# Graph attention followed by a top-2 mixture-of-experts feed-forward layer

A Trainium2 kernel in raw Bass, and a series of changes to it. Each change is traced through the code, then its result is given.

The kernel runs attention over token tiles, routes each token to two of `E` experts, and runs the expert feed-forward in blocks of 128 rows. Five engine programs (`sp`, `pool`, `act`, `pe`, `dve`) run side by side and are ordered only by named semaphores, whose waits count tiles, blocks or other steps. `pipeline` unrolls the first and last steps in Python and runs the middle ones in a `Fori` loop, where the step number is a register. The vector engine builds `tables` and `table8`, from which the other engines load block rows, weight slots and semaphore counts. Expert weights sit in two slots as high and low parts, and `split_lo` counts the low parts that the Pool engine has made.

## The inputs

The reference program's inputs, by name, type and shape:

~~~text
x: float32 [1354, 256]
adj: float32 [1354, 1354]
L0_gnn_Wq: float32 [256, 256]
L0_gnn_bq: float32 [256]
L0_gnn_Wk: float32 [256, 256]
L0_gnn_bk: float32 [256]
L0_gnn_Wv: float32 [256, 256]
L0_gnn_bv: float32 [256]
L0_ffn_router_w: float32 [256, 8]
L0_ffn_router_b: float32 [8]
L0_ffn_w1: float32 [8, 256, 512]
L0_ffn_b1: float32 [8, 512]
L0_ffn_wg: float32 [8, 512, 512]
L0_ffn_bg: float32 [8, 512]
L0_ffn_wv: float32 [8, 512, 512]
L0_ffn_bv: float32 [8, 512]
L0_ffn_w2: float32 [8, 512, 256]
L0_ffn_b2: float32 [8, 256]
~~~

## The kernel

This version passes the check below. Parts that the changes do not touch are left out, as marked.

~~~python
from contextlib import ExitStack
import concourse.bass as bass
from concourse import mybir
P = 128
ALU = mybir.AluOpType
ACT = mybir.ActivationFunctionType
AX_X = mybir.AxisListType.X
F32 = mybir.dt.float32
F32R = mybir.dt.float32r
BF16 = mybir.dt.bfloat16
I32 = mybir.dt.int32
U32 = mybir.dt.uint32
EPS = 1e-5
BANK = 512
def known(t, n):
    return not isinstance(t, int) or 0 <= t < n
def wait(eng, sem, value):
    if not isinstance(value, int) or value > 0:
        eng.wait_ge(sem, value)
def wait_apart(eng, passed, *waits):
    for sem, value in waits:
        wait(eng, sem, value)
    if any(not isinstance(value, int) for _, value in waits):
        eng.sem_inc(passed)
def pipeline(eng, step, first, last, total):
    for s in range(first):
        step(s)
    with eng.Fori(first, last) as s:
        step(s)
    for s in range(last, total):
        step(s)
def attention_then_top2_experts(
    nc, x, adj, Wq, bq, Wk, bk, Wv, bv, router_w, router_b, w1, b1, wg, bg, wv, bvv, w2, b2, out
):
    N, D = x.shape
    E, _, H = w1.shape
    TOPK = 2
    TILES = -(-N // P)
    LAST = N - (TILES - 1) * P
    KD, KH = D // P, H // P
    REGION = TILES * P + P
    BLOCKS = (TOPK * N + E - 1 + E * (P - 1)) // P
    SLOTS = 2
    SIZES = [KD * H, KH * H, KH * H, KH * D]
    AT = [sum(SIZES[:i]) for i in range(4)]
    W_SIZE = sum(SIZES)
    B_SIZES = [H, H, H, D]
    B_AT = [sum(B_SIZES[:i]) for i in range(4)]
    B_SIZE = sum(B_SIZES)
    B_SLOTS = 3
    COLS = [H, H, H, D]
    CHUNKS = [(c, min(BANK, N - c)) for c in range(0, N, BANK)]
    PER = BANK // P
    GROUPS = [(g, min(PER, TILES - g)) for g in range(0, TILES, PER)]
    SCALE = float(D) ** -0.5
    def width(t):
        return LAST if isinstance(t, int) and t == TILES - 1 else P
    def span(t, n):
        return slice(t * P, t * P + n) if isinstance(t, int) else bass.ds(t * P, n)
    with ExitStack() as ctx:
        def sem(name):
            return ctx.enter_context(nc.semaphore(name))
        def at(row, i):
            return row[:, i:i + 1] if isinstance(i, int) else row[:, bass.ds(i, 1)]
        def tile_of(buf, i, n):
            return (buf[:n, i, :] if isinstance(i, int) else
                    buf[:n, bass.ds(i, 1), :].rearrange("p a n -> p (a n)"))
        base, top = -(-nc.sbuf_base // 32) * 32, nc.sbuf_usable_end
        class Area:
            def __init__(self, at, end):
                self.at, self.end = at, end
            def place(self, name, shape, dt=F32):
                size = 2 if dt == BF16 else 4
                for s in shape[1:]:
                    size *= s
                t = nc.alloc_sbuf_tensor_at(name, shape, dt, offset=self.at)
                self.at += -(-size // 32) * 32
                assert self.at <= self.end, (name, self.at, self.end)
                return t
        SLOT_BYTES = 2 * W_SIZE * 4
# ... lines 81 to 174 left out
        ps = ctx.enter_context(nc.psum_tensor("ps", [P, 8, BANK], F32))
        flat = ps[:, :, :].rearrange("p b n -> p (b n)")
        xs = nc.dram_tensor("expert_rows", [E * REGION, D], F32, kind="Internal").ap()
        biases = nc.dram_tensor("biases", [E, B_SIZE], F32, kind="Internal").ap()
        ys = nc.dram_tensor("expert_out", [BLOCKS * P, D], F32, kind="Internal").ap()
# ... lines 180 to 222 left out
        def r32(ap):
            return ap.bitcast(F32)
        PASSES = ((1, 0), (0, 1), (0, 0))
# ... lines 226 to 228 left out
        def _(sp):
            def load_small(dst, src):
                n_small[0] += 16
                with nc.allow_non_contiguous_dma("biases"):
                    sp.dma_start(dst, src).then_inc(small_in, 16)
            def load_adj(t):
                n = width(t)
                sp.dma_start(adj_sb[:n, :], adj[span(t, n), :]).then_inc(adj_in, 16)
# ... lines 237 to 255 left out
            def ahead(s):
                if known(s + 1, TILES):
                    wait(sp, logits_done, s + 1)
                    load_adj(s + 1)
            pipeline(sp, ahead, 0, TILES - 2, TILES)
            sp.wait_ge(ends_done, 1)
            for e in range(E):
                row = sp.value_load(table8[0:1, 0, e:e + 1], min_val=0, max_val=E * REGION - P)
                sp.dma_start(xs[bass.ds(row, P), :], zeros[:, :]).then_inc(padded, 16)
            sp.wait_ge(padded, 16 * E)
            sp.wait_ge(rows_done, 1)
            sp.wait_ge(scattered, 16 * TOPK * TILES)
            def rows(s):
                if known(s + 3, BLOCKS):
                    wait(sp, bT_mm, s + 3)
                    row = sp.value_load(at(tables[0:1, 0, :], s + 3), min_val=0, max_val=E * REGION - P)
                    sp.dma_start(xblk[:, :], xs[bass.ds(row, P), :]).then_inc(rows_in, 16)
                if known(s - 2, BLOCKS):
                    wait(sp, y_sum, s - 1)
                    sp.dma_start(ys[span(s - 2, P), :], ysum[:, :]).then_inc(y_out, 16)
            for s in range(-3, 0):
                rows(s)
# ... lines 278 to 287 left out
        def _(pool):
# ... lines 289 to 291 left out
            nc.gpsimd.memset(zeros[:, :], 0.0).then_inc(consts, 1)
            pool.wait_ge(zeros_set, 2)
            nc.gpsimd.affine_select(out=ident[:, :], in_=ident[:, :], compare_op=ALU.not_equal, fill=1.0,
                                    base=0, pattern=[[-1, P]], channel_multiplier=1).then_inc(consts, 1)
            nc.gpsimd.affine_select(out=tri[:, :], in_=tri[:, :], compare_op=ALU.is_gt, fill=0.0,
                                    base=0, pattern=[[1, P]], channel_multiplier=-1).then_inc(consts, 1)
            nc.gpsimd.iota(iota8[:, :], pattern=[[1, E]], base=0, channel_multiplier=0,
                           allow_small_or_imprecise_dtypes=True).then_inc(iotas, 1)
            nc.gpsimd.iota(region_base[:, :], pattern=[[REGION, E]], base=0, channel_multiplier=0,
                           allow_small_or_imprecise_dtypes=True).then_inc(iotas, 1)
            nc.gpsimd.iota(thresholds[:, :, :], pattern=[[0, E], [P, TILES]], base=0, channel_multiplier=0,
# ... lines 303 to 305 left out
            nc.gpsimd.memset(up_to[:, :, :], 1.0).then_inc(zeros_set, 1)
            pool.wait_ge(zeros_set, 3)
            nc.gpsimd.affine_select(out=up_to[:, :, :], in_=up_to[:, :, :], compare_op=ALU.is_ge, fill=0.0,
                                    base=0, pattern=[[1, E], [-1, E]], channel_multiplier=0).then_inc(iotas, 1)
            def matrix(e, p, s):
                w = tile_of(weights[:, :, 2 * AT[p]:2 * (AT[p] + SIZES[p])], e % SLOTS, P)
                return w.rearrange("p (k s n) -> p k s n", s=2, n=COLS[p])[:, :, s, :]
            def staging(p):
                return staged[:, AT[p]:AT[p] + SIZES[p]].rearrange("p (k n) -> p k n", n=COLS[p])
            def source(e, p):
                w = (w1, wg, wv, w2)[p]
                w = w[e] if isinstance(e, int) else w[bass.ds(e, 1), :, :].rearrange("a k n -> (a k) n")
                return w.rearrange("(k p) n -> p k n", p=P)
            def load_hi(e, p):
                pool.dma_start(matrix(e, p, 0), source(e, p)).then_inc(hi_in[p], 16)
            def make_lo(e, p):
                if isinstance(e, int) and e == 0:
                    pool.wait_ge(first_in[p], 16)
                else:
                    pool.wait_ge(staged_in[p], 16 * e)
                pool.wait_ge(hi_in[p], 16 * (e + 1))
                nc.gpsimd.tensor_tensor(matrix(e, p, 1), staging(p), r32(matrix(e, p, 0)), ALU.subtract
                                        ).then_inc(split_lo, 1)
            def load_next(e, p):
                if isinstance(e, int) and e == E - 1:
                    return
                wait_apart(pool, pool_passed, (split_lo, 4 * e + p + 1))
                pool.dma_start(staging(p), source(e + 1, p)).then_inc(staged_in[p], 16)
            def load_bias(e):
                src = biases[e:e + 1, :] if isinstance(e, int) else biases[bass.ds(e, 1), :]
                pool.dma_start(tile_of(bias, e % B_SLOTS, P), src.broadcast_to([P, B_SIZE])).then_inc(bias_in, 16)
            for p in range(4):
                load_hi(0, p)
            pool.wait_ge(bias_rows_in, 64)
            for e in range(B_SLOTS):
                if e:
                    pool.wait_ge(bias_in, 16 * e)
                load_bias(e)
            for p in range(4):
                make_lo(0, p)
            for t in range(TILES):
                n = width(t)
                pool.wait_ge(posi_done, t + 1)
                for k in range(TOPK):
                    pool.indirect_dma_start(
                        out=xs, out_offset=bass.IndirectOffsetOnAxis(ap=posi_all[:n, t, k:k + 1], axis=0),
                        in_=xn2_all[:n, t, :], in_offset=None).then_inc(scattered, 16)
            pool.wait_ge(router_mm, TILES)
            pool.wait_ge(tables_done, 1)
            pool.wait_ge(rows_in, 16)
            for p in range(4):
                load_hi(1, p)
                pool.dma_start(staging(p), source(1, p)).then_inc(staged_in[p], 16)
            for p in range(4):
                make_lo(1, p)
                load_next(1, p)
            def expert(e):
                done = pool.value_load(at(table8[0:1, 1, :], e), min_val=1, max_val=BLOCKS)
                used = (h_mm, g_mm, u_mm, y_mm)
                for p in range(2):
                    wait_apart(pool, pool_passed, (used[p], done))
                    load_hi(e, p)
                make_lo(e, 0)
                load_next(e, 0)
                wait_apart(pool, pool_passed, (used[2], done))
                load_hi(e, 2)
                for p in (1, 2):
                    make_lo(e, p)
                    load_next(e, p)
                wait_apart(pool, pool_passed, (used[3], done))
                load_hi(e, 3)
                if not isinstance(e, int):
                    wait_apart(pool, pool_passed, (y_sum, done), (bias_in, 16 * (e + 1)))
                    load_bias(e + 1)
                make_lo(e, 3)
                load_next(e, 3)
            with pool.Fori(SLOTS, E - 1) as e:
                expert(e)
            expert(E - 1)
            pool.wait_ge(y_out, 16 * BLOCKS)
            for k in range(TOPK):
                for t in range(TILES):
                    n = width(t)
                    pool.indirect_dma_start(
                        out=picked[:n, t, k, :], out_offset=None, in_=ys,
                        in_offset=bass.IndirectOffsetOnAxis(ap=ypos_i[:n, t, k:k + 1], axis=0)
                    ).then_inc(gathered[t][k], 16)
        @block.scalar
        def _(act):
            def copy(o, i):
                return nc.scalar.activation(o, i, ACT.Copy)
            def by_k(ap, k):
                return ap.rearrange("p (k n) -> p k n", k=k)
            for n in range(3):
                act.wait_ge(wT_mm, n + 1)
                copy(wT["qkv"[n]][0][:, :, :], by_k(ps[:, 4 + n, :], KD)).then_inc(wT_hi, 1)
            n_k = 0
            for g, (t0, n) in enumerate(GROUPS):
                for t in range(t0, t0 + n):
                    w, c = width(t), (t - t0) * P
                    act.wait_ge(xnT_done, t + 1)
                    if t == t0 and g > 0:
                        act.wait_ge(q_mm, KD * g)
                    copy(xT[0][:, :, c:c + w], by_k(ps[:, t % 2, 0:D], KD)[:, :, 0:w]).then_inc(xT_hi, 1)
                    if t > 0:
# ... lines 411 to 431 left out
            def q_part(t):
                n = width(t)
                wait(act, scores_mm, t)
                copy(qs[0][:, :, :n], qT[:, :, span(t, n)]).then_inc(q_hi, 1)
# ... lines 436 to 476 left out
            def experts(s):
                if known(s, BLOCKS):
                    wait(act, hT_mm, s + 1)
                    wait(act, u_mm, s)
                    copy(hT[0][:, :, :], by_k(ps[:, 0, :], KH)).then_inc(hT_hi, 1)
                if known(s - 1, BLOCKS):
                    wait(act, gT_mm, s)
                    wait(act, y_mm, s - 1)
                    copy(gT[0][:, :, :], by_k(ps[:, 4, :], KH)).then_inc(gT_hi, 1)
                if known(s, BLOCKS):
                    wait(act, g_sum, s + 1)
                    wait(act, gated_done, s)
                    nc.scalar.activation(silu[:, :], gsum[:, :], ACT.Silu).then_inc(silu_done, 1)
                if known(s + 2, BLOCKS):
                    wait(act, bT_mm, s + 3)
                    wait(act, h_mm, s + 2)
                    copy(bT[0][:, :, :], by_k(ps[:, 6, 0:D], KD)).then_inc(bT_hi, 1)
# ... lines 494 to 497 left out
        def _(pe):
            def product(o, pairs, inc=None):
                m = [(a[i], b[j]) for a, b in pairs for i, j in PASSES]
                for n, (a, b) in enumerate(m):
                    last = nc.tensor.matmul(o, a, b, start=n == 0, stop=n == len(m) - 1)
                return last
# ... lines 504 to 512 left out
            def both(pair, *index):
                return [buf[index] for buf in pair]
            def transpose_x(t):
                w = width(t)
                pe.wait_ge(xn_done, t + 1)
                if t >= 2:
                    pe.wait_ge(xT_lo, t - 1)
                for k in range(KD):
                    last = nc.tensor.transpose(ps[:, t % 2, k * P:k * P + w],
                                               xn[:w, t % 2, k * P:(k + 1) * P], ident[:w, :w])
                last.then_inc(xnT_done, 1)
            transpose_x(0)
            for g, (t0, n) in enumerate(GROUPS):
# ... lines 526 to 537 left out
                size = min(N, (t0 + n) * P) - t0 * P
                for name, done, summed in (("k", k_mm, k_sum), ("q", q_mm, q_sum)):
                    for m in range(KD):
                        if g > 0:
                            pe.wait_ge(summed, KD * (g - 1) + m + 1)
                        product(ps[:, (4 if name == "k" else 6) + m, 0:size],
                                [(both(wT[name], slice(None), k, slice(m * P, (m + 1) * P)),
                                  both(xT, slice(None), k, slice(0, size))) for k in range(KD)]
                                ).then_inc(done, 1)
            def tiles(s):
                if known(s - 1, TILES):
# ... lines 549 to 558 left out
                if known(s - 3, TILES):
                    t = s - 3
                    n = width(t)
                    wait(pe, xn2T_done, t + 1)
                    wait(pe, rscore, t)
                    for k in range(KD):
                        last = nc.tensor.matmul(ps[:n, 7, 256:256 + E], xn2T[:, k, :n], rw[:, k, :],
# ... lines 566 to 615 left out
            nc.tensor.matmul(ps[:, 7, 288:288 + E], ones[:, :], counted[:, :], start=True, stop=True
                             ).then_inc(total_mm, 1)
            def weights_of(b, p):
                before = pe.value_load(at(tables[0:1, 2, :], b), min_val=0, max_val=4 * (E - 1))
                slot = pe.value_load(at(tables[0:1, 1, :], b), min_val=0, max_val=SLOTS - 1)
                pe.wait_ge(split_lo, before + (p + 1))
                return slot
            def part(slot, p, k, s, n):
                c = 2 * AT[p] + (2 * k + s) * COLS[p]
                return weights[:, bass.ds(slot, 1), c:c + n].rearrange("p a n -> p (a n)")
            def against(o, stationary, slot, p, K):
                m = [(k, i, j) for k in range(K) for i, j in PASSES]
                for n, (k, i, j) in enumerate(m):
                    last = nc.tensor.matmul(o, stationary[i][:, k, :], part(slot, p, k, j, COLS[p]),
                                            start=n == 0, stop=n == len(m) - 1)
                return last
            def experts(s):
                if known(s, BLOCKS):
                    wait(pe, h_sum, s + 1)
                    wait(pe, hT_lo, s)
                    for k in range(KH):
                        last = nc.tensor.transpose(ps[:, 0, k * P:(k + 1) * P], hsum[:, k * P:(k + 1) * P],
                                                   ident[:, :])
                    last.then_inc(hT_mm, 1)
                if known(s - 2, BLOCKS):
                    slot = weights_of(s - 2, 3)
                    wait(pe, gT_lo, s - 1)
                    wait(pe, y_sum, s - 2)
                    for k in range(KH):
                        nc.tensor.matmul(ps[:, 5, :], gT[0][:, k, :], part(slot, 3, k, 0, 2 * D),
                                         start=k == 0, stop=False)
                        last = nc.tensor.matmul(ps[:, 5, 0:D], gT[1][:, k, :], part(slot, 3, k, 0, D),
                                                start=False, stop=k == KH - 1)
                    last.then_inc(y_mm, 1)
                if known(s - 1, BLOCKS):
                    wait(pe, gated_done, s)
                    wait(pe, gT_lo, s - 1)
                    for k in range(KH):
                        last = nc.tensor.transpose(ps[:, 4, k * P:(k + 1) * P], gated[:, k * P:(k + 1) * P],
                                                   ident[:, :])
                    last.then_inc(gT_mm, 1)
                if known(s, BLOCKS):
                    slot = weights_of(s, 1)
                    wait(pe, hT_lo, s + 1)
                    wait(pe, g_sum, s)
                    against(ps[:, 2, :], hT, slot, 1, KH).then_inc(g_mm, 1)
                if known(s + 1, BLOCKS):
                    slot = weights_of(s + 1, 0)
                    wait(pe, bT_lo, s + 2)
                    wait(pe, h_sum, s + 1)
                    against(ps[:, 1, :], bT, slot, 0, KD).then_inc(h_mm, 1)
                if known(s + 2, BLOCKS):
                    wait(pe, rows_in, 16 * (s + 3))
                    wait(pe, bT_lo, s + 2)
                    for k in range(KD):
                        last = nc.tensor.transpose(ps[:, 6, k * P:(k + 1) * P], xblk[:, k * P:(k + 1) * P],
                                                   ident[:, :])
                    last.then_inc(bT_mm, 1)
                if known(s, BLOCKS):
                    slot = weights_of(s, 2)
                    wait(pe, u_sum, s)
                    against(ps[:, 3, :], hT, slot, 2, KH).then_inc(u_mm, 1)
            pe.wait_ge(tables_done, 1)
            for s in (-2, -1):
                experts(s)
            pipeline(pe, experts, 3, BLOCKS - 2, BLOCKS + 2)
        @block.vector
        def _(dve):
            V = nc.vector
            def sub(o, a, b):
                return V.tensor_tensor(o, a, b, ALU.subtract)
            MAGIC = float(0x5f3759df)
            def rsqrt(var, half, y, tmp, done, count):
                def step(ins):
                    nonlocal count
                    count = count + 1
                    ins.then_inc(done, 1)
                    wait(dve, done, count)
                step(V.tensor_scalar(half, var, EPS, None, ALU.add))
                step(V.tensor_scalar(y.bitcast(I32), half.bitcast(I32), -0.5, MAGIC, ALU.mult, ALU.add))
                step(V.tensor_scalar(half, half, -0.5, None, ALU.mult))
                for _ in range(3):
                    step(V.tensor_tensor(tmp, y, y, ALU.mult))
                    step(V.tensor_tensor(tmp, tmp, half, ALU.mult))
                    step(V.scalar_tensor_tensor(y, tmp, 1.5, y, ALU.add, ALU.mult))
                return count
            NEWTON = 12
# ... lines 703 to 706 left out
            dve.wait_ge(small_in, n_small[0])
            V.tensor_scalar(bqk[:, 0, :], bqk[:, 0, :], SCALE / 2, None, ALU.mult).then_inc(bq_done, 1)
            def ln_group(g):
                t0, n = GROUPS[g]
                dve.wait_ge(x_in[g], 16 if t0 + n < TILES else 32)
                for t in range(t0, t0 + n):
                    V.bn_stats(stats[:width(t), t, :], x1[:width(t), t, :]).then_inc(stat_done, 1)
                dve.wait_ge(mv_done, t0 + 1)
                for t in range(t0, t0 + n):
                    dve.wait_ge(stat_done, t + 1)
                    V.bn_aggr(mv[:width(t), t, :], stats[:width(t), t, :]).then_inc(mv_done, 1)
                dve.wait_ge(mv_done, t0 + n + 1)
                c = slice(t0, t0 + n)
                rsqrt(mv[:, c, 1], rs[:, 0, c], rs[:, 1, c], rs[:, 2, c], newton1, NEWTON * g)
            def normalise(t):
                w = width(t)
                if t >= 2:
                    dve.wait_ge(xnT_done, t - 1)
                V.tensor_scalar(xn[:w, t % 2, :], x1[:w, t, :], mv[:w, t, 0:1], rs[:w, 1, t:t + 1],
                                ALU.subtract, ALU.mult).then_inc(xn_done, 1)
            def v_rows(t):
                w = width(t)
                dve.wait_ge(v_mm, t + 1)
                if t >= 2:
                    dve.wait_ge(v_lo, t - 1)
                V.tensor_tensor(vtmp[:w, t % 2, :], ps[:w, 2 + t % 2, 0:D], bv_row[:w, :], ALU.add
                                ).then_inc(v_sum, 1)
            def v_rest(t):
                w = width(t)
                dve.wait_ge(v_hi, t + 1)
                sub(v[:w, t, 1, :], vtmp[:w, t % 2, :], r32(v[:w, t, 0, :])).then_inc(v_lo, 1)
            def x_rest(t, c):
                w = width(t)
                dve.wait_ge(xT_hi, t + 1)
                sub(xT[1][:, :, c:c + w], ps[:, t % 2, 0:D].rearrange("p (k n) -> p k n", k=KD)[:, :, 0:w],
                    r32(xT[0][:, :, c:c + w])).then_inc(xT_lo, 1)
# ... lines 743 to 772 left out
            def q_rest(t):
                n = width(t)
                wait(dve, q_hi, t + 1)
                sub(qs[1][:, :, :n], qT[:, :, span(t, n)], r32(qs[0][:, :, :n])).then_inc(q_lo, 1)
            q_rest(0)
            dve.wait_ge(split_lo, 4)
            def tiles(s):
                if known(s - 1, TILES):
                    t = s - 1
                    n = width(t)
                    for c, (k0, kn) in enumerate(GROUPS):
                        wait(dve, pT_hi, len(GROUPS) * t + c + 1)
                        for rows, ks, kc in ((P, k0, kn if k0 + kn < TILES else kn - 1),
                                             (LAST, TILES - 1, 1 if k0 + kn == TILES else 0)):
                            if kc:
                                o = sub(pT[1][:rows, ks:ks + kc, :n],
                                        ps[:rows, 3 + c, :].rearrange("p (k n) -> p k n", n=P)
                                        [:, ks - k0:ks - k0 + kc, 0:n],
                                        r32(pT[0][:rows, ks:ks + kc, :n]))
                        o.then_inc(pT_lo, 1)
                if known(s - 3, TILES):
                    t = s - 3
                    n = width(t)
                    if isinstance(t, int) and t == TILES - 1:
                        dve.wait_ge(cleared, 3)
                    wait(dve, router_mm, t + 1)
                    V.tensor_tensor(scores[:n, :], ps[:n, 7, 256:256 + E], rb[:n, :], ALU.add
                                    ).then_inc(rscore, 1)
                    wait_apart(dve, dve_passed, (rscore, t + 1))
                    V.max(top8[:n, :], scores[:n, :]).then_inc(rmax, 1)
                    V.tensor_copy(tile_of(scores_all, t, n), scores[:n, :]).then_inc(rkept, 1)
                    wait_apart(dve, dve_passed, (rmax, t + 1))
                    V.max_index(top_idx[:n, :], top8[:n, :], scores[:n, :]).then_inc(ridx, 1)
                    wait(dve, ridx, t + 1)
                    V.tensor_copy(top_idxf[:n, 0:TOPK], top_idx[:n, 0:TOPK]).then_inc(ridxf, 1)
                    wait(dve, ridxf, t + 1)
                    for k, op in enumerate((ALU.min, ALU.max)):
                        V.tensor_tensor(pair[:n, k:k + 1], top_idxf[:n, 0:1], top_idxf[:n, 1:2], op
                                        ).then_inc(rpair, 1)
                    wait(dve, rpair, TOPK * (t + 1))
                    for k in range(TOPK):
                        V.tensor_scalar(tile_of(hot_all[:, :, k, :], t, n), iota8[:n, :], pair[:n, k:k + 1], None,
                                        ALU.is_equal).then_inc(hot, 1)
                    wait(dve, hot, TOPK * (t + 1))
                    V.tensor_tensor(chosen[:n, :], tile_of(hot_all[:, :, 0, :], t, n),
                                    tile_of(hot_all[:, :, 1, :], t, n), ALU.add).then_inc(chosen_done, 1)
                if known(s, TILES):
                    t = s
                    n = width(t)
                    wait_apart(dve, dve_passed, (adj_in, 16 * (t + 1)), (scores_mm, t + 1))
                    V.tensor_tensor_reduce(out=probs[:n, :], in0=flat[:n, 0:N], in1=adj_sb[:n, :],
                                           scale=2.0, scalar=-3.0e38, op0=ALU.add, op1=ALU.max,
                                           accum_out=rowmax[:n, :]).then_inc(logits_done, 1)
                    wait(dve, logits_done, t + 1)
                    V.tensor_scalar(negmax[:n, :], rowmax[:n, :], -1.0, None, ALU.mult).then_inc(negmax_done, 1)
                if known(s - 3, TILES):
                    t = s - 3
# ... lines 830 to 835 left out
                    wait(dve, rank_sum, t + 1)
                    for k in range(TOPK):
                        V.tensor_tensor(hot_place[:n, k, :], tile_of(hot_all[:, :, k, :], t, n), place_in[:n, :],
                                        ALU.mult).then_inc(rank_hot, 1)
                    wait(dve, rank_hot, TOPK * (t + 1))
                    V.tensor_reduce(tile_of(pos_all, t, n), hot_place[:n, :, :], AX_X, ALU.add
                                    ).then_inc(pos_done, 1)
                    wait(dve, pos_done, t + 1)
                    V.tensor_copy(tile_of(posi_all, t, n), tile_of(pos_all, t, n)).then_inc(posi_done, 1)
                if known(s - 2, TILES):
# ... lines 846 to 848 left out
                    V.tensor_scalar(tile_of(xn2_all, t, n), tile_of(x1, t, n), mv2[:n, 0:1], ln2[:n, 1:2],
                                    ALU.subtract, ALU.mult).then_inc(xn2_done, 1)
                if known(s + 1, TILES):
                    q_rest(s + 1)
                if known(s - 1, TILES):
# ... lines 854 to 859 left out
                    V.scalar_tensor_tensor(mixed[:n, :], ps[:n, 6, 0:D], rowinv[:n, :], tile_of(x1, t, n),
                                           ALU.mult, ALU.add).then_inc(mix_half, 1)
                    wait(dve, mix_half, t + 1)
                    V.scalar_tensor_tensor(tile_of(x1, t, n), ps[:n, 6, D:2 * D], rowinv[:n, :], mixed[:n, :],
                                           ALU.mult, ALU.add).then_inc(mix_sum, 1)
                    wait_apart(dve, dve_passed, (mix_sum, t + 1))
                    V.bn_stats(st2[:n, :], tile_of(x1, t, n)).then_inc(st2_done, 1)
                    wait_apart(dve, dve_passed, (st2_done, t + 1), (xn2_done, t))
                    V.bn_aggr(mv2[:n, :], st2[:n, :]).then_inc(mv2_done, 1)
                    wait(dve, mv2_done, t + 1)
            dve.wait_ge(iotas, 5)
            dve.wait_ge(counted_done, 1)
            pipeline(dve, tiles, 4, TILES - 2, TILES + 3)
            steps = [0]
            def table(ins):
                steps[0] += 1
                ins.then_inc(tab, 1)
                dve.wait_ge(tab, steps[0])
            nblk, upto, weight, ends, shift = (count[:, i, :] for i in range(5))
            last = count[:, 5, 0:1]
            tokens = ps[:, 7, 288:288 + E]
            b, e_of, row, t0_, t1_ = (block_f[:, i, 0:BLOCKS] for i in range(5))
            p0, p1 = passed[:, 0, 0:BLOCKS, :], passed[:, 1, 0:BLOCKS, :]
            def over_blocks(c):
                return c.rearrange("p (a e) -> p a e", a=1).broadcast_to([P, BLOCKS, E])
            def into(i):
                return tables[:, i, 0:BLOCKS]
            dve.wait_ge(total_mm, 1)
            V.tensor_tensor(table8[:, 0, :], tokens, region_base[:, :], ALU.add).then_inc(ends_done, 1)
            table(V.tensor_tensor(over[:, :, :], tokens.rearrange("p (e a) -> p e a", a=1).broadcast_to([P, E, TILES]),
                                  thresholds[:, :, :], ALU.is_gt))
            table(V.tensor_reduce(nblk, over[:, :, :], AX_X, ALU.add))
            table(V.tensor_scalar(nblk, nblk, 1.0, None, ALU.max))
            table(V.tensor_tensor(spread[:, :, :], up_to[:, :, :],
                                  nblk.rearrange("p (a e) -> p a e", a=1).broadcast_to([P, E, E]), ALU.mult))
            table(V.tensor_reduce(upto, spread[:, :, :], AX_X, ALU.add))
            table(V.tensor_scalar(weight, nblk, -float(P), float(REGION), ALU.mult, ALU.add))
            table(V.tensor_scalar(last, upto[:, E - 1:E], -1.0, None, ALU.add))
            table(V.tensor_scalar(b, block_no[:, 0:BLOCKS], last, None, ALU.min))
            table(V.tensor_tensor(p0, over_blocks(upto), b.rearrange("p (b a) -> p b a", a=1)
                                  .broadcast_to([P, BLOCKS, E]), ALU.is_le))
            table(V.tensor_tensor(p1, p0, over_blocks(weight), ALU.mult))
            table(V.tensor_reduce(row, p1, AX_X, ALU.add))
            V.scalar_tensor_tensor(into(0), b, float(P), row, ALU.mult, ALU.add).then_inc(rows_done, 1)
            table(V.tensor_reduce(e_of, p0, AX_X, ALU.add))
            table(V.tensor_copy(into(4), e_of))
            table(V.tensor_single_scalar(into(1), into(4), 1, ALU.bitwise_and))
            table(V.tensor_scalar(t0_, e_of, float(B_SLOTS), -float(B_SLOTS), ALU.is_ge, ALU.mult))
            table(V.tensor_scalar(t1_, e_of, float(2 * B_SLOTS), -float(B_SLOTS), ALU.is_ge, ALU.mult))
            table(V.tensor_tensor(t0_, t0_, t1_, ALU.add))
            table(V.tensor_tensor(into(4), t0_, e_of, ALU.add))
            table(V.tensor_scalar(into(2), e_of, 4.0, None, ALU.mult))
            table(V.tensor_scalar(into(3), e_of, 16.0, 16.0, ALU.mult, ALU.add))
            table(V.tensor_copy(table8[:, 1, SLOTS:E], upto[:, 0:E - SLOTS]))
            table(V.tensor_copy(table8[:, 1, 0:1], upto[:, E - 2:E - 1]))
            table(sub(ends, upto, nblk))
            table(V.scalar_tensor_tensor(shift, ends, float(P), region_base[:, :], ALU.mult, ALU.subtract))
            table(V.tensor_tensor(hot_delta[:, :, :], hot_all[:, :, :, :].rearrange("p t k e -> p (t k) e"),
                                  shift.rearrange("p (a e) -> p a e", a=1).broadcast_to([P, TILES * TOPK, E]),
                                  ALU.mult))
            at_row = rs[:, 0:2, :].rearrange("p a t -> p (a t)")
            table(V.tensor_reduce(at_row, hot_delta[:, :, :], AX_X, ALU.add))
            table(V.tensor_tensor(ypos_i[:, :, :].rearrange("p t k -> p (t k)"), at_row,
                                  pos_all[:, :, :].rearrange("p t k -> p (t k)"), ALU.add))
            def over_experts(c):
                return c.rearrange("p (t a) -> p t a", a=1).broadcast_to([P, TILES, E])
            table(V.tensor_reduce(gate_s[:, 0, :], scores_all[:, :, :], AX_X, ALU.max))
            sub(gate_e[:, :, :], scores_all[:, :, :], over_experts(gate_s[:, 0, :])).then_inc(gate_in, 1)
            dve.wait_ge(gate_in, 1)
            V.memset(table8[:, 1, 1:2], 0).then_inc(tables_done, 1)
            def bias_of(b):
                need = dve.value_load(at(tables[0:1, 3, :], b), min_val=16, max_val=16 * E)
                slot = dve.value_load(at(tables[0:1, 4, :], b), min_val=0, max_val=B_SLOTS - 1)
                dve.wait_ge(bias_in, need)
                return slot
            def bias_row(slot, p):
                return tile_of(bias[:, :, B_AT[p]:B_AT[p] + B_SIZES[p]], slot, P)
            def experts(s):
                if known(s, BLOCKS):
                    wait(dve, hT_hi, s + 1)
                    sub(hT[1][:, :, :], ps[:, 0, :].rearrange("p (k n) -> p k n", n=P), r32(hT[0][:, :, :])
                        ).then_inc(hT_lo, 1)
                if known(s - 2, BLOCKS):
                    slot = bias_of(s - 2)
                    wait(dve, y_mm, s - 1)
                    wait(dve, y_out, 16 * (s - 2))
                    V.tensor_tensor(yhalf[:, :], ps[:, 5, 0:D], bias_row(slot, 3), ALU.add).then_inc(y_lower, 1)
                    wait(dve, y_lower, s - 1)
                    V.tensor_tensor(ysum[:, :], ps[:, 5, D:2 * D], yhalf[:, :], ALU.add).then_inc(y_sum, 1)
                if known(s - 1, BLOCKS):
                    wait(dve, gT_hi, s)
                    sub(gT[1][:, :, :], ps[:, 4, :].rearrange("p (k n) -> p k n", n=P), r32(gT[0][:, :, :])
                        ).then_inc(gT_lo, 1)
                if known(s, BLOCKS):
                    slot_s = bias_of(s)
                    wait(dve, g_mm, s + 1)
                    wait(dve, silu_done, s)
                    V.tensor_tensor(gsum[:, :], ps[:, 2, :], bias_row(slot_s, 1), ALU.add).then_inc(g_sum, 1)
                if known(s + 1, BLOCKS):
                    slot = bias_of(s + 1)
                    wait(dve, h_mm, s + 2)
                    wait(dve, hT_mm, s + 1)
                    V.tensor_tensor(hsum[:, :], ps[:, 1, :], bias_row(slot, 0), ALU.add).then_inc(h_sum, 1)
                if known(s + 2, BLOCKS):
                    wait(dve, bT_hi, s + 3)
                    sub(bT[1][:, :, :], ps[:, 6, 0:D].rearrange("p (k n) -> p k n", n=P), r32(bT[0][:, :, :])
                        ).then_inc(bT_lo, 1)
                if known(s, BLOCKS):
                    wait(dve, u_mm, s + 1)
                    wait(dve, gated_done, s)
                    V.tensor_tensor(vsum[:, :], ps[:, 3, :], bias_row(slot_s, 2), ALU.add).then_inc(u_sum, 1)
                    wait(dve, u_sum, s + 1)
                    wait(dve, silu_done, s + 1)
                    wait(dve, gT_mm, s)
                    V.tensor_tensor(gated[:, :], vsum[:, :], silu[:, :], ALU.mult).then_inc(gated_done, 1)
            for s in (-2, -1):
                experts(s)
# ... lines 977 to 979 left out
            table(V.reciprocal(gate_s[:, 2, :], gate_s[:, 1, :]))
            table(V.tensor_tensor(gate_e[:, :, :], gate_e[:, :, :], over_experts(gate_s[:, 2, :]), ALU.mult))
            for k in range(TOPK):
                table(V.tensor_tensor(gate_h[:, :, :], gate_e[:, :, :], hot_all[:, :, k, :], ALU.mult))
                table(V.tensor_reduce(gates[:, k, :], gate_h[:, :, :], AX_X, ALU.add))
            for k in range(TOPK):
                for t in range(TILES):
                    n = width(t)
# ... lines 988 to 990 left out
                    V.scalar_tensor_tensor((x1, result)[k][:n, t, :], picked[:n, t, k, :], gates[:n, k, t:t + 1],
                                           x1[:n, t, :], ALU.mult, ALU.add).then_inc((part_added, added)[k], 1)
_INS = ["x", "adj", "L0_gnn_Wq", "L0_gnn_bq", "L0_gnn_Wk", "L0_gnn_bk", "L0_gnn_Wv", "L0_gnn_bv",
        "L0_ffn_router_w", "L0_ffn_router_b", "L0_ffn_w1", "L0_ffn_b1", "L0_ffn_wg", "L0_ffn_bg",
        "L0_ffn_wv", "L0_ffn_bv", "L0_ffn_w2", "L0_ffn_b2"]
def kernel(**inputs):
# ... lines 997 to 1001 left out
    for name in _INS:
        a = np.ascontiguousarray(inputs[name])
        arrays[f"in_{name}"] = a
        args.append(nc.dram_tensor(f"in_{name}", a.shape, mybir.dt.from_np(a.dtype), kind="ExternalInput").ap())
    n, d = inputs["x"].shape
    args.append(nc.dram_tensor("out", (n, d), F32, kind="ExternalOutput").ap())
# ... lines 1008 to 1010 left out
~~~

## The check

Each version is built for the chip and then run in the instruction-level simulator with its race detector on. The run must end, and the outputs must be finite and agree with the reference within bounds. A version can fail by a data race (a PSUM bank conflict among them), a semaphore race, a deadlock, NaN or inf, wrong values, a read of memory that it has not written, or a refusal by the build. The simulator fills memory that was never written with NaN and refuses most reads of bytes that still belong to an earlier tile.

## Change 1, to the kernel above

~~~diff
--- before.py
+++ after.py
@@ -638,9 +638,9 @@
                                                    ident[:, :])
                     last.then_inc(hT_mm, 1)
                 if known(s - 2, BLOCKS):
-                    slot = weights_of(s - 2, 3)
                     wait(pe, gT_lo, s - 1)
                     wait(pe, y_sum, s - 2)
+                    slot = weights_of(s - 2, 3)
                     for k in range(KH):
                         nc.tensor.matmul(ps[:, 5, :], gT[0][:, k, :], part(slot, 3, k, 0, 2 * D),
                                          start=k == 0, stop=False)
@@ -655,14 +655,14 @@
                                                    ident[:, :])
                     last.then_inc(gT_mm, 1)
                 if known(s, BLOCKS):
-                    slot = weights_of(s, 1)
                     wait(pe, hT_lo, s + 1)
                     wait(pe, g_sum, s)
-                    against(ps[:, 2, :], hT, slot, 1, KH).then_inc(g_mm, 1)
+                    slot_s = weights_of(s, 1)
+                    against(ps[:, 2, :], hT, slot_s, 1, KH).then_inc(g_mm, 1)
                 if known(s + 1, BLOCKS):
-                    slot = weights_of(s + 1, 0)
                     wait(pe, bT_lo, s + 2)
                     wait(pe, h_sum, s + 1)
+                    slot = weights_of(s + 1, 0)
                     against(ps[:, 1, :], bT, slot, 0, KD).then_inc(h_mm, 1)
                 if known(s + 2, BLOCKS):
                     wait(pe, rows_in, 16 * (s + 3))
@@ -672,9 +672,9 @@
                                                    ident[:, :])
                     last.then_inc(bT_mm, 1)
                 if known(s, BLOCKS):
-                    slot = weights_of(s, 2)
                     wait(pe, u_sum, s)
-                    against(ps[:, 3, :], hT, slot, 2, KH).then_inc(u_mm, 1)
+                    slot_s = weights_of(s, 2)
+                    against(ps[:, 3, :], hT, slot_s, 2, KH).then_inc(u_mm, 1)
             pe.wait_ge(tables_done, 1)
             for s in (-2, -1):
                 experts(s)
@@ -798,7 +798,7 @@
                     wait(dve, router_mm, t + 1)
                     V.tensor_tensor(scores[:n, :], ps[:n, 7, 256:256 + E], rb[:n, :], ALU.add
                                     ).then_inc(rscore, 1)
-                    wait_apart(dve, dve_passed, (rscore, t + 1))
+                    wait(dve, rscore, t + 1)
                     V.max(top8[:n, :], scores[:n, :]).then_inc(rmax, 1)
                     V.tensor_copy(tile_of(scores_all, t, n), scores[:n, :]).then_inc(rkept, 1)
                     wait_apart(dve, dve_passed, (rmax, t + 1))
~~~

The change moves each `weights_of` call in the tensor engine's `experts` below the neighbouring waits, renames two slots to `slot_s`, and replaces one `wait_apart` on `rscore` by a plain `wait`. Two things are to be checked: whether each product still starts only after its `split_lo` count and its other semaphores are reached, and whether `V.max` reads `scores` only after `rscore` reaches `t + 1`.

`weights_of` issues two `value_load`s and then `pe.wait_ge(split_lo, before + (p + 1))`. Row 2 of `tables` holds `e_of` times 4.0, so for expert `e` the parts 3, 1, 0 and 2 wait for 4e+4, 4e+2, 4e+1 and 4e+3. At each of the four places the call now stands after the neighbouring waits and still ahead of the first matmul. Between its old and new positions there are only waits, so nothing is incremented or written there, and every product needs the same set of conditions as before. `slot_s` holds `weights_of(s, 1)` when the `g_mm` product uses it and is reloaded by `weights_of(s, 2)` before the `u_mm` product; `slot` is reloaded for blocks `s - 2` and `s + 1`.

`rscore` rises once per tile, on completion of the addition that writes `scores`, so `t + 1` means that tile `t` is written. `wait` emits `wait_ge` for a register value and for any integer above 0, and `t + 1` is always one of these. `wait_apart` made the same wait and then, for register values, raised `passed`, on which no printed line waits. `V.max` therefore still follows the write.

Verdict: it passes the check.

Result: the version passed the check.

## Change 2, to the kernel above

~~~diff
--- before.py
+++ after.py
@@ -655,14 +655,14 @@
                                                    ident[:, :])
                     last.then_inc(gT_mm, 1)
                 if known(s, BLOCKS):
-                    slot = weights_of(s, 1)
                     wait(pe, hT_lo, s + 1)
                     wait(pe, g_sum, s)
-                    against(ps[:, 2, :], hT, slot, 1, KH).then_inc(g_mm, 1)
+                    slot_s = weights_of(s, 1)
+                    against(ps[:, 2, :], hT, slot_s, 1, KH).then_inc(g_mm, 1)
                 if known(s + 1, BLOCKS):
-                    slot = weights_of(s + 1, 0)
                     wait(pe, bT_lo, s + 2)
                     wait(pe, h_sum, s + 1)
+                    slot = weights_of(s + 1, 0)
                     against(ps[:, 1, :], bT, slot, 0, KD).then_inc(h_mm, 1)
                 if known(s + 2, BLOCKS):
                     wait(pe, rows_in, 16 * (s + 3))
~~~

The change moves the `weights_of` calls for the `g_mm` and `h_mm` products below the two waits that used to follow them, and names the first slot `slot_s`. Two things are to be checked: whether each `against` call still receives the slot loaded for its own block and matrix, and whether both products still start only after `split_lo` and their other semaphores reach the required values.

Under `known(s, BLOCKS)` the name `slot_s` is set from `weights_of(s, 1)` and used in the next line by `against(ps[:, 2, :], hT, slot_s, 1, KH)`. `slot` is then set from `weights_of(s + 1, 0)` directly before `against(ps[:, 1, :], bT, slot, 0, KD)`. The product for block `s - 2` has already used its own `slot`, and the `u_mm` product still loads one from `weights_of(s, 2)`. Definition and use share one condition, so at `s = BLOCKS` the `g_mm` pair is skipped whole. Each call gets its own block and matrix.

The `g_mm` product needs `hT_lo` at `s + 1`, `g_sum` at `s` and `split_lo` at 4e+2; the `h_mm` product needs `bT_lo` at `s + 2`, `h_sum` at `s + 1` and `split_lo` at 4e+1, with `e` the expert of its own block. For expert 3 the two `split_lo` counts are 14 and 13. In both cases all three waits (a wait for 0 is not emitted) stand on the tensor queue before the first matmul. Exchanging them moves no increment and no write, so no circle of waits can form, and neither product can start earlier.

Verdict: it passes the check.

Result: the version passed the check.

## Change 3, on top of change 1

~~~diff
--- before.py
+++ after.py
@@ -893,8 +893,9 @@
             table(V.tensor_tensor(spread[:, :, :], up_to[:, :, :],
                                   nblk.rearrange("p (a e) -> p a e", a=1).broadcast_to([P, E, E]), ALU.mult))
             table(V.tensor_reduce(upto, spread[:, :, :], AX_X, ALU.add))
-            table(V.tensor_scalar(weight, nblk, -float(P), float(REGION), ALU.mult, ALU.add))
+            V.tensor_scalar(weight, nblk, -float(P), float(REGION), ALU.mult, ALU.add).then_inc(tab, 1)
             table(V.tensor_scalar(last, upto[:, E - 1:E], -1.0, None, ALU.add))
+            steps[0] += 1
             table(V.tensor_scalar(b, block_no[:, 0:BLOCKS], last, None, ALU.min))
             table(V.tensor_tensor(p0, over_blocks(upto), b.rearrange("p (b a) -> p b a", a=1)
                                   .broadcast_to([P, BLOCKS, E]), ALU.is_le))
~~~

The `weight` instruction now increments `tab` without a wait of its own, and its step is added to `steps[0]` after the `table` call for `last`. Two things are to be checked: whether the `tab` value awaited after the `last` instruction can be reached only once `last` is written, before `b` reads it, and whether `weight` is complete before `p1` reads it.

Before `weight`, five `table` calls have run: `over`, two on `nblk`, `spread` and `upto`. `steps[0]` is 5, and the fifth call waited for `tab` at 5. `weight` is then issued with an increment and no wait. The call for `last` raises `steps[0]` to 6, attaches another increment, and waits for 6. Two increments are now outstanding, from `weight` and from `last`, while the wait asks for only one above 5. The completion of `weight` takes `tab` to 6 by itself and opens the wait while `last` can still be in the pipeline. The next instruction, `b`, reads `last` as its per-partition scalar, with no vector instruction between them. The Trainium skill ("VectorE: DVE Perf Modes") says that the drain does not make this safe: a `[P,1]` result of `tensor_reduce` used as the next instruction's scalar, with no semaphore between them, is read stale.

`steps[0] += 1` makes the count 7, and the call for `b` raises it to 8 and waits for 8. Five increments plus `weight`, `last` and `b` make exactly 8, so `weight` is complete before `p1`. That comes too late for `b`: its read of `last` races with the write, on a chip as well.

Verdict: it fails with a data race.

Result: the version failed with a data race.

~~~text
RaceCondition: Single-core race (core 0)
READ(count_88) without proper synchronization with prior op WRITE(count_88) which is DVE instruction #587, but this READ is only synchronized with DVE instructions through #586.
Prior Instruction I-4683 : DVE TensorScalarPtr out=[dt.float32@count_88_set+40:[[64, 128], [1, 1]]] in=[dt.float32@count_88_set+15:[[64, 128], [1, 1]], -1] op0=AluOpType.add reverse0=False op1=AluOpType.bypass reverse1=False apply_transpose=False is_tensor_scalar_addr=False is_scalar_tensor_tensor=False is_tensor_tensor_scan=False negate_second_output=False  update:S[tab]++1
[cut]
~~~

## Change 4, to the kernel above

~~~diff
--- before.py
+++ after.py
@@ -798,7 +798,7 @@
                     wait(dve, router_mm, t + 1)
                     V.tensor_tensor(scores[:n, :], ps[:n, 7, 256:256 + E], rb[:n, :], ALU.add
                                     ).then_inc(rscore, 1)
-                    wait_apart(dve, dve_passed, (rscore, t + 1))
+                    wait(dve, rscore, t + 1)
                     V.max(top8[:n, :], scores[:n, :]).then_inc(rmax, 1)
                     V.tensor_copy(tile_of(scores_all, t, n), scores[:n, :]).then_inc(rkept, 1)
                     wait_apart(dve, dve_passed, (rmax, t + 1))
~~~

The wait on `rscore` before `V.max` becomes a plain `wait`, so the `dve_passed` increment that followed it inside the loop is gone. Two things are to be checked: whether the register-valued wait, now directly in front of `V.max`, still holds it until `scores` is written, and whether no other wait depends on the `dve_passed` increment that is removed.

The addition into `scores[:n, :]` carries `.then_inc(rscore, 1)`, once per tile, so `rscore` reaches `t + 1` when tile `t` is written. The Trainium skill ("VectorE: DVE Perf Modes") says that the drain does not make a read after a write on this engine safe, and no other instruction stands between the two here, so this wait is required. `wait` calls `eng.wait_ge` for every value that is not an integer, and for integers above 0; `t + 1` is at least 1. In the loop `n` is `P`, so the operands of `V.max` have fixed addresses and only the wait uses a register. `wait(dve, ridx, t + 1)` stands in the same way directly before the copy into `top_idxf`. `V.max` is held until `scores` is complete.

`wait_apart` waits on the `(sem, value)` pairs and uses `passed` only in `eng.sem_inc(passed)`. It does that only for register values, so tiles outside the loop add nothing to `dve_passed`, and its value is no tile count. The semaphores that carry this tile's results, `rscore`, `rmax`, `rkept` and `ridx`, keep their increments. `wait(pe, rscore, t)`, which guards the router columns of bank 7, sees the same counts, and no printed line waits on `dve_passed`, so no ordering is lost.

Verdict: it passes the check.

Result: the version passed the check.
